# A change to a kernel

A Trainium2 kernel in Tile for eight cores. Each change is traced through the code before it is run; then its result is given, and at the end why.

## The inputs

From the reference program:

~~~python
kernel_name = 'mk_rec_standalone_d1_rec_5a0562'
def setup_float32(seed: int = 0):
    np.random.seed(seed)
    _w = jnp.asarray
    def _rec_inputs():
        import jax
        import jax.numpy as jnp
        _rk = jax.random.key(0)
        r_x = -0.000520686 + 1.00062 * jax.random.normal(jax.random.fold_in(_rk, 1), (1024, 64, 16), jnp.float32)
        return r_x
    r_x = _rec_inputs()
    def _L0_rec_setup():
        import jax, jax.numpy as jnp
        import numpy as np
        B, F, E = (2048, 64, 16)
        CROSS = [128, 128, 128]
        def _cin_forward(x, Ws, bs, fc_w, fc_b, split_half=True):
            x0 = x
            h = x
            xs = []
            n = len(Ws)
            for i in range(n):
                z = jnp.einsum('bfe,bge->bfge', x0, h)
                Bn, f0, fh, e = z.shape
                z = z.reshape(Bn, f0 * fh, e)
                y = jnp.einsum('oc,bce->boe', Ws[i], z) + bs[i][None, :, None]
                if split_half and i != n - 1:
                    half = y.shape[1] // 2
                    x_i, h = (y[:, :half, :], y[:, half:, :])
                else:
                    x_i, h = (y, y)
                xs.append(x_i)
            pooled = jnp.sum(jnp.concatenate(xs, axis=1), axis=2)
            return pooled @ fc_w.T + fc_b
        key = jax.random.key(0)
        ks = jax.random.split(key, 16)
        x = jax.random.normal(ks[0], (B, F, E), dtype=jnp.float32)
        prev = F
        ws, bs = ([], [])
        fc_in = 0
        for i, out_ch in enumerate(CROSS):
            in_ch = F * prev
            s = 1.0 / np.sqrt(in_ch)
            ws.append(jax.random.uniform(ks[1 + 2 * i], (out_ch, in_ch), jnp.float32, -s, s))
            bs.append(jax.random.uniform(ks[2 + 2 * i], (out_ch,), jnp.float32, -s, s))
            if i != len(CROSS) - 1:
                out_ch //= 2
            prev = out_ch
            fc_in += prev
        sfc = 1.0 / np.sqrt(fc_in)
        fc_w = jax.random.uniform(ks[10], (1, fc_in), jnp.float32, -sfc, sfc)
        fc_b = jax.random.uniform(ks[11], (1,), jnp.float32, -sfc, sfc)
        return {'x': x, 'W0': ws[0], 'b0': bs[0], 'W1': ws[1], 'b1': bs[1], 'W2': ws[2], 'b2': bs[2], 'fc_w': fc_w, 'fc_b': fc_b}
    _L0_rec_all = _L0_rec_setup()
    _L0_rec_in = {k: v for k, v in _L0_rec_all.items() if k in ('W0', 'b0', 'W1', 'b1', 'W2', 'b2', 'fc_w', 'fc_b', )}
    del _L0_rec_all
    return {
        "r_x": r_x,
        "L0_rec_W0": _L0_rec_in["W0"],
        "L0_rec_b0": _L0_rec_in["b0"],
        "L0_rec_W1": _L0_rec_in["W1"],
        "L0_rec_b1": _L0_rec_in["b1"],
        "L0_rec_W2": _L0_rec_in["W2"],
        "L0_rec_b2": _L0_rec_in["b2"],
        "L0_rec_fc_w": _L0_rec_in["fc_w"],
        "L0_rec_fc_b": _L0_rec_in["fc_b"],
    }
def setup_inputs():
    return {k: jnp.asarray(v).astype(jnp.bfloat16) for k, v in setup_float32(0).items()}
~~~

## The kernel

This version passes the check below.

~~~python
import numpy as np
import ml_dtypes
import concourse.bass as bass
from concourse import mybir
BF = mybir.dt.bfloat16
F32 = mybir.dt.float32
AF = mybir.ActivationFunctionType
ALU = mybir.AluOpType
P = 96
EG = [(0, 7), (7, 7), (14, 2)]
def input_shard_spec():
    return {"r_x": (("core_a", "core_b", "hbm"), None, None)}
def kernel(tc, ins, outs):
    nc = tc.nc
    x, W0d, W1d, W2d = ins["r_x"], ins["L0_rec_W0"], ins["L0_rec_W1"], ins["L0_rec_W2"]
    b0d, b1d, b2d = ins["L0_rec_b0"], ins["L0_rec_b1"], ins["L0_rec_b2"]
    fcw, fcb = ins["L0_rec_fc_w"], ins["L0_rec_fc_b"]
    eye = np.eye(128, dtype=np.float32)
    cst = np.zeros((128, 128 + 65), dtype=np.float32)
    cst[:, :128] = eye
    cst[64:, 128:192] = eye[:64, :64]
    cst_d = nc.inline_tensor(cst.astype(ml_dtypes.bfloat16), "consts")
    def diag(t, r0, r1, off):
        a = t[r0:r1].rearrange("p a b -> p (a b)")[:, 0:1]
        return bass.AP(a.tensor, a.offset + off, [list(a.ap[0]), [P + 1, 64]])
    with tc.sbuf_pool(name="s", bufs=1) as pool, tc.psum_pool(name="acc", bufs=1) as pacc, \
            tc.psum_pool(name="ring", bufs=3) as ring:
        cs = pool.tile([128, 193], BF, name="cs")
        nc.sync.dma_start(out=cs[:], in_=cst_d[:, :])
        ident = cs[:, 0:128]
        xt = pool.tile([128, 128, 16], BF, name="xt")
        nc.scalar.dma_start(out=xt[:, 0:64, :], in_=x[:, :, :])
        nc.sync.dma_start(out=xt[:, 64:128, :], in_=x[:, :, :])
        W2 = pool.tile([128, 4096], BF, name="W2")
        W0 = pool.tile([128, 64, 64], BF, name="W0")
        W1 = pool.tile([128, 4096], BF, name="W1")
        nc.scalar.dma_start(out=W0[:].rearrange("p a b -> p (a b)"), in_=W0d[:, :])
        nc.sync.dma_start(out=W2[:], in_=W2d[:, :])
        nc.scalar.dma_start(out=W1[:], in_=W1d[:, :])
        fcP = pool.tile([128, 2], BF, name="fcP")
        fc1 = pool.tile([64, 1], BF, name="fc1")
        bP = pool.tile([128, 3], BF, name="bP")
        fcbS = pool.tile([1, 1], BF, name="fcbS")
        crow = pool.tile([1, 7, 65], BF, name="crow")
        ones = pool.tile([1, 128], BF, name="ones")
        nc.gpsimd.dma_start(out=fcP[:], in_=fcw[0, :].rearrange("(a p) -> p a", p=128))
        nc.gpsimd.dma_start(out=fc1[:], in_=fcw[0, 64:128].rearrange("(p a) -> p a", a=1))
        for i, bd in enumerate((b0d, b1d, b2d)):
            nc.gpsimd.dma_start(out=bP[:, i:i + 1], in_=bd[:].rearrange("(p a) -> p a", a=1))
        nc.gpsimd.dma_start(out=fcbS[:], in_=fcb[:].rearrange("(p a) -> p a", a=1))
        b0r = b0d[64:128]
        nc.gpsimd.dma_start(out=crow[:, :, 0:64], in_=bass.AP(b0r.tensor, b0r.offset, [[1, 1], [0, 7], [1, 64]]))
        nc.vector.memset(ones[:], 1.0)
        RA = pool.tile([128, 65], BF, name="RA")
        RAh = pool.tile([128, 65], BF, name="RAh")
        idh = pool.tile([64, 64], BF, name="idh")
        nc.vector.tensor_copy(RA[:], cs[:, 128:193])
        nc.vector.tensor_copy(RA[0:64, 64:65], fcP[0:64, 0:1])
        nc.vector.tensor_scalar(RAh[:], RA[:], 0.5, None, ALU.mult)
        nc.vector.tensor_scalar(idh[:], cs[0:64, 0:64], 0.5, None, ALU.mult)
        RT = pool.tile([128, 97], BF, name="RT")
        nc.vector.memset(RT[:], 0.0)
        nc.vector.tensor_copy(RT[0:64, 96:97], fc1[:])
        WA = pool.tile([128, 17, 65], BF, name="WA")
        WT = pool.tile([128, 17, 64], BF, name="WT")
        nc.vector.memset(WA[64:128, 16, :], 0.0)
        XX = pool.tile([128, 2048], BF, name="XX")
        for h in range(2):
            ps = ring.tile([128, 8, 128], BF, name="r")
            for e in range(8):
                nc.tensor.transpose(ps[:, e, :], xt[:, :, 8 * h + e], ident)
            (nc.vector.tensor_copy if h == 0 else nc.scalar.copy)(
                XX[:, 1024 * h:1024 * h + 1024], ps[:].rearrange("p a b -> p (a b)"))
        G, B = {}, {0: XX}
        for kind, i in (("g", 1), ("b", 1), ("g", 2), ("b", 2), ("g", 3), ("b", 3), ("g", 4)):
            t = pool.tile([128, 2048], BF, name=f"{kind}{i}")
            top = 4 * i if kind == "g" else i
            bot = top + 16 if kind == "g" else i
            nc.sync.dma_start(out=t[0:64, :], in_=XX[top:top + 64, :])
            nc.scalar.dma_start(out=t[64:128, :], in_=XX[bot:bot + 64, :])
            (G if kind == "g" else B)[i] = t
        order = [(1, 0), (1, 1), (2, 0), (2, 1), (1, 2), (2, 2), (3, 0), (3, 1), (3, 2), (1, 3), (2, 3), (3, 3),
                 (4, 0), (4, 1), (4, 2), (4, 3)]
        z = []
        for c, (k, b) in enumerate(order):
            t = pool.tile([128, 2048], BF, name=f"z{c}")
            eng = nc.gpsimd if c in (2, 7, 11) else nc.vector
            eng.tensor_tensor(out=t[:], in0=G[k][:], in1=B[b][:], op=ALU.mult)
            z.append(t)
        t = pool.tile([128, 2048], BF, name="z16")
        nc.scalar.activation(t[0:64, :], XX[0:64, :], AF.Square)
        nc.gpsimd.tensor_copy(t[64:128, :], XX[64:128, :])
        z.append(t)
        W0r = pool.tile([128, 96, P], BF, name="W0r")
        nc.vector.tensor_copy(W0r[:, 0:64, 0:64], W0[:])
        nc.vector.tensor_copy(W0r[:, 0:64, 64:96], W0[:, :, 0:32])
        nc.vector.tensor_copy(W0r[:, 64:96, :], W0r[:, 0:32, :])
        def chunks(dst, src, r0, r1, rhs, rhsh, n, name):
            for c0 in range(0, 17, 7):
                cc = list(range(c0, min(c0 + 7, 17)))
                pw = ring.tile([128, 7, n], F32, name="r")
                for c in cc:
                    if c == 16:
                        nc.tensor.matmul(pw[0:64, c - c0, :], lhsT=diag(src, r0, r1, 0), rhs=rhs,
                                         start=True, stop=True, skip_group_check=True)
                        continue
                    k, b = order[c]
                    for h in range(2):
                        g = 4 * k + 16 * h
                        r = rhsh if g - b == 32 else rhs
                        o = pw[64 * h:64 * h + 64, c - c0, :]
                        nc.tensor.matmul(o, lhsT=diag(src, r0, r1, b * P + g), rhs=r, start=True, stop=False,
                                         skip_group_check=True)
                        nc.tensor.matmul(o, lhsT=diag(src, r0, r1, g * P + b), rhs=r, start=False, stop=True,
                                         skip_group_check=True)
                if cc[-1] == 16:
                    nc.scalar.copy(dst[:, c0:16, :], pw[:, 0:16 - c0, :])
                    nc.scalar.copy(dst[0:64, 16, :], pw[0:64, 16 - c0, :])
                else:
                    nc.scalar.copy(dst[:, c0:c0 + 7, :], pw[:])
        chunks(WA, W0r, 0, 128, RA[:], RAh[:], 65, "a")
        pv = ring.tile([128, 65], F32, name="r")
        for f in range(64):
            nc.tensor.matmul(pv[64:128, f:f + 1], lhsT=W2[:, 64 * f:64 * f + 64], rhs=fcP[:, 1:2],
                             start=True, stop=True, skip_group_check=True)
        nc.scalar.copy(RT[64:128, 0:64], pv[64:128, 0:64])
        nc.scalar.copy(RT[64:128, 64:96], pv[64:128, 0:32])
        pu = ring.tile([128, 2], F32, name="r")
        nc.tensor.matmul(pu[64:128, 0:1], lhsT=RT[64:128, 0:64], rhs=bP[64:128, 1:2], start=True, stop=True,
                         skip_group_check=True)
        nc.scalar.copy(WA[64:128, 16, 64:65], pu[64:128, 0:1])
        nc.tensor.matmul(pu[0:1, 1:2], lhsT=fcP[0:64, 0:1], rhs=bP[0:64, 0:1], start=True, stop=False,
                         skip_group_check=True)
        nc.tensor.matmul(pu[0:1, 1:2], lhsT=fc1[:], rhs=bP[0:64, 1:2], start=False, stop=False,
                         skip_group_check=True)
        nc.tensor.matmul(pu[0:1, 1:2], lhsT=fcP[:, 1:2], rhs=bP[:, 2:3], start=False, stop=True,
                         skip_group_check=True)
        cc_ = pool.tile([1, 1], F32, name="cc")
        nc.vector.scalar_tensor_tensor(out=cc_[:], in0=fcbS[:], scalar=1.0 / 16.0, in1=pu[0:1, 1:2],
                                       op0=ALU.mult, op1=ALU.add)
        nc.vector.tensor_copy(crow[:, :, 64], cc_[:].to_broadcast([1, 7]))
        Tb = pool.tile([64, 96, P], BF, name="Tb")
        V1T = pool.tile([64, 64], BF, name="V1T")
        for i, f0 in enumerate(range(0, 64, 5)):
            n = min(5, 64 - f0)
            pt = ring.tile([128, 5, 97], F32, name="r")
            for j in range(n):
                f = f0 + j
                nc.tensor.matmul(pt[0:64, j, :], lhsT=W1[:, 64 * f:64 * f + 64], rhs=RT[:], start=True, stop=True,
                                 skip_group_check=True)
            cp = nc.vector.tensor_copy if i % 2 else nc.scalar.copy
            cp(Tb[:, f0:f0 + n, :], pt[0:64, 0:n, 0:96])
            cp(V1T[:, f0:f0 + n], pt[0:64, 0:n, 96])
        nc.vector.tensor_copy(Tb[:, 64:96, :], Tb[:, 0:32, :])
        H = [pacc.tile([128, 7, 65], F32, name=f"H{i}") for i in range(3)]
        for c in range(17):
            for gi, (e0, ne) in enumerate(EG):
                for e in range(e0, e0 + ne):
                    nc.tensor.matmul(H[gi][:, e - e0, :], lhsT=z[c][:, 128 * e:128 * e + 128], rhs=WA[:, c, :],
                                     start=(c == 0 and e == e0), stop=False, skip_group_check=True)
        for gi, (e0, ne) in enumerate(EG):
            nc.tensor.matmul(H[gi][:, 0:ne, :], lhsT=ones[:], rhs=crow[:, 0:ne, :], start=False, stop=True,
                             skip_group_check=True)
        chunks(WT, Tb, 0, 64, cs[0:64, 0:64], idh[:], 64, "t")
        pv1 = ring.tile([128, 64], F32, name="r")
        nc.tensor.matmul(pv1[64:128, :], lhsT=V1T[:], rhs=cs[0:64, 0:64], start=True, stop=True)
        nc.scalar.copy(WT[64:128, 16, :], pv1[64:128, :])
        Gp = [pacc.tile([128, 8, 64], F32, name=f"Gp{i}") for i in range(2)]
        for c in range(17):
            for e in range(16):
                nc.tensor.matmul(Gp[e // 8][:, e % 8, :], lhsT=z[c][:, 128 * e:128 * e + 128], rhs=WT[:, c, :],
                                 start=(c == 0 and e % 8 == 0), stop=(c == 16), skip_group_check=True)
        HS = pool.tile([128, 16, 65], F32, name="HS")
        for gi, (e0, ne) in enumerate(EG):
            nc.scalar.copy(HS[:, e0:e0 + ne, :], H[gi][:, 0:ne, :])
        acc = pool.tile([128, 3], F32, name="accs")
        nc.vector.reduce_sum(acc[:, 0:1], HS[:, :, 64], axis=mybir.AxisListType.X)
        scr = pool.tile([128, 8, 64], F32, name="scr")
        for i in range(2):
            nc.vector.tensor_tensor(out=scr[:], in0=HS[:, 8 * i:8 * i + 8, 0:64], in1=Gp[i][:], op=ALU.mult)
            nc.vector.reduce_sum(acc[:, i + 1:i + 2], scr[:].rearrange("p a b -> p (a b)"), axis=mybir.AxisListType.X)
        res = pool.tile([128, 1], BF, name="res")
        resf = pool.tile([128, 1], F32, name="resf")
        nc.vector.reduce_sum(resf[:], acc[:], axis=mybir.AxisListType.X)
        nc.vector.tensor_copy(res[:], resf[:])
        pr = ring.tile([1, 128], F32, name="r")
        nc.tensor.matmul(pr[:], lhsT=res[:], rhs=ident, start=True, stop=True)
        mine = pool.tile([1, 128], BF, name="mine")
        every = pool.tile([1, 8, 128], BF, name="every")
        nc.vector.tensor_copy(mine[:], pr[:])
        with tc.collective(replica_groups=[list(range(8))], shared_outs=[every[:]], sems=1) as cc:
            (recv,) = cc.sems
            cc.remote_dma_broadcast_einops(every[:], mine[:], remote_sem=recv, repeat="R p f -> S p R f")
            cc.wait_inc(recv, 16, acquire=[every[:]])
        nc.sync.dma_start(out=outs[0][:, :].rearrange("(o n) c -> o (n c)", o=1), in_=every[:].rearrange("p a b -> p (a b)"))
~~~

## The check

Each version is built for the chip and then run in the instruction-level simulator with its race detector on. The run must end, and the outputs must be finite and agree with the reference within bounds. A version can fail by a data race, a semaphore race, a deadlock, NaN or inf, wrong values, a read of memory that it has not written, or a refusal by the build. The simulator fills memory that was never written with NaN and refuses most reads of bytes that still belong to an earlier tile. Tile gives a tile its slot at its first write; tiles of one tag take their slots in the order in which the code first writes them, while other ready work may be reordered; a deadlock over slots is found when the kernel is built. The race detector takes semaphore waits and drains, with what follows from them, as order. Queue order serves between TensorE's matmuls and transposes, except in the row-tile case below; on another engine it does not order a compute instruction's write after an earlier compute instruction's read, whatever the distance. It also counts as data races, when nothing orders them, two engines on one PSUM bank and 32-partition quadrant, reads included; two matmuls from different row tiles of one tiling mode into one bank and quadrant; and two Pool instructions in which different Q7 cores both read or both write the same 16 partitions, the cores being counted from each operand's start partition. A wait on an engine's compute instruction covers its earlier compute instructions. Most reads of SBUF or PSUM bytes last written under another tensor's name are refused, padding included.

## Change 1, to the kernel above

~~~diff
--- before.py
+++ after.py
@@ -6,189 +6,241 @@
 F32 = mybir.dt.float32
 AF = mybir.ActivationFunctionType
 ALU = mybir.AluOpType
-P = 96
+CORES = ("core_a", "core_b", "hbm")
+ALL = [list(range(8))]
+NR = 98
 EG = [(0, 7), (7, 7), (14, 2)]
 def input_shard_spec():
-    return {"r_x": (("core_a", "core_b", "hbm"), None, None)}
+    return {"r_x": (CORES, None, None), "L0_rec_W1": (None, CORES), "L0_rec_W2": (None, CORES)}
 def kernel(tc, ins, outs):
     nc = tc.nc
     x, W0d, W1d, W2d = ins["r_x"], ins["L0_rec_W0"], ins["L0_rec_W1"], ins["L0_rec_W2"]
     b0d, b1d, b2d = ins["L0_rec_b0"], ins["L0_rec_b1"], ins["L0_rec_b2"]
     fcw, fcb = ins["L0_rec_fc_w"], ins["L0_rec_fc_b"]
-    eye = np.eye(128, dtype=np.float32)
-    cst = np.zeros((128, 128 + 65), dtype=np.float32)
-    cst[:, :128] = eye
-    cst[64:, 128:192] = eye[:64, :64]
-    cst_d = nc.inline_tensor(cst.astype(ml_dtypes.bfloat16), "consts")
-    def diag(t, r0, r1, off):
-        a = t[r0:r1].rearrange("p a b -> p (a b)")[:, 0:1]
-        return bass.AP(a.tensor, a.offset + off, [list(a.ap[0]), [P + 1, 64]])
+    cst_d = nc.inline_tensor(np.eye(128, dtype=np.float32).astype(ml_dtypes.bfloat16), "consts")
+    cstf_d = nc.inline_tensor(np.eye(128, dtype=np.float32), "constf")
+    pv_ = nc.vector.partition_id()
+    ps_ = nc.sync.partition_id()
+    def col(d):
+        return d.rearrange("(p a) -> p a", a=1)
     with tc.sbuf_pool(name="s", bufs=1) as pool, tc.psum_pool(name="acc", bufs=1) as pacc, \
             tc.psum_pool(name="ring", bufs=3) as ring:
-        cs = pool.tile([128, 193], BF, name="cs")
-        nc.sync.dma_start(out=cs[:], in_=cst_d[:, :])
-        ident = cs[:, 0:128]
-        xt = pool.tile([128, 128, 16], BF, name="xt")
-        nc.scalar.dma_start(out=xt[:, 0:64, :], in_=x[:, :, :])
-        nc.sync.dma_start(out=xt[:, 64:128, :], in_=x[:, :, :])
-        W2 = pool.tile([128, 4096], BF, name="W2")
-        W0 = pool.tile([128, 64, 64], BF, name="W0")
-        W1 = pool.tile([128, 4096], BF, name="W1")
-        nc.scalar.dma_start(out=W0[:].rearrange("p a b -> p (a b)"), in_=W0d[:, :])
-        nc.sync.dma_start(out=W2[:], in_=W2d[:, :])
-        nc.scalar.dma_start(out=W1[:], in_=W1d[:, :])
-        fcP = pool.tile([128, 2], BF, name="fcP")
+        warm = pool.tile([128, 512], BF, name="warm")
+        nc.vector.memset(warm[:], 0.0)
+        fc2 = pool.tile([128, 1], BF, name="fc2")
+        W2 = pool.tile([128, 8, 64], BF, name="W2")
+        xt = pool.tile([128, 131, 16], BF, name="xt")
+        ident = pool.tile([128, 128], BF, name="ident")
+        identf = pool.tile([128, 128], F32, name="identf")
+        W1 = pool.tile([128, 8, 64], BF, name="W1")
+        An = pool.tile([64, NR * 64], BF, name="An")
+        W0t = pool.tile([64, 512], BF, name="W0t")
+        fc0 = pool.tile([64, 1], BF, name="fc0")
         fc1 = pool.tile([64, 1], BF, name="fc1")
         bP = pool.tile([128, 3], BF, name="bP")
-        fcbS = pool.tile([1, 1], BF, name="fcbS")
-        crow = pool.tile([1, 7, 65], BF, name="crow")
-        ones = pool.tile([1, 128], BF, name="ones")
-        nc.gpsimd.dma_start(out=fcP[:], in_=fcw[0, :].rearrange("(a p) -> p a", p=128))
-        nc.gpsimd.dma_start(out=fc1[:], in_=fcw[0, 64:128].rearrange("(p a) -> p a", a=1))
+        cc_ = pool.tile([1, 2], BF, name="cc")
+        KR = pool.tile([128, 129], BF, name="KR")
+        nc.gpsimd.memset(KR[:], 0.0)
+        nc.sync.dma_start(out=W2[:].rearrange("p a b -> p (a b)"), in_=W2d[:, :])
+        nc.scalar.dma_start(out=fc2[:], in_=col(fcw[0, 128:256]))
+        nc.sync.dma_start(out=xt[:, 0:64, :], in_=x[:, :, :])
+        nc.scalar.dma_start(out=ident[:], in_=cst_d[:, :])
+        nc.scalar.dma_start(out=W1[:].rearrange("p a b -> p (a b)"), in_=W1d[:, :])
+        nc.sync.dma_start(out=An[:, 0:4096], in_=W0d[64:128, :])
+        nc.scalar.dma_start(out=fc1[:], in_=col(fcw[0, 64:128]))
+        nc.scalar.dma_start(out=fc0[:], in_=col(fcw[0, 0:64]))
+        nc.sync.dma_start(out=W0t[:], in_=W0d[0:64, bass.ds(ps_ * 512, 512)])
         for i, bd in enumerate((b0d, b1d, b2d)):
-            nc.gpsimd.dma_start(out=bP[:, i:i + 1], in_=bd[:].rearrange("(p a) -> p a", a=1))
-        nc.gpsimd.dma_start(out=fcbS[:], in_=fcb[:].rearrange("(p a) -> p a", a=1))
-        b0r = b0d[64:128]
-        nc.gpsimd.dma_start(out=crow[:, :, 0:64], in_=bass.AP(b0r.tensor, b0r.offset, [[1, 1], [0, 7], [1, 64]]))
-        nc.vector.memset(ones[:], 1.0)
-        RA = pool.tile([128, 65], BF, name="RA")
-        RAh = pool.tile([128, 65], BF, name="RAh")
-        idh = pool.tile([64, 64], BF, name="idh")
-        nc.vector.tensor_copy(RA[:], cs[:, 128:193])
-        nc.vector.tensor_copy(RA[0:64, 64:65], fcP[0:64, 0:1])
-        nc.vector.tensor_scalar(RAh[:], RA[:], 0.5, None, ALU.mult)
-        nc.vector.tensor_scalar(idh[:], cs[0:64, 0:64], 0.5, None, ALU.mult)
-        RT = pool.tile([128, 97], BF, name="RT")
-        nc.vector.memset(RT[:], 0.0)
-        nc.vector.tensor_copy(RT[0:64, 96:97], fc1[:])
-        WA = pool.tile([128, 17, 65], BF, name="WA")
-        WT = pool.tile([128, 17, 64], BF, name="WT")
-        nc.vector.memset(WA[64:128, 16, :], 0.0)
-        XX = pool.tile([128, 2048], BF, name="XX")
-        for h in range(2):
-            ps = ring.tile([128, 8, 128], BF, name="r")
-            for e in range(8):
-                nc.tensor.transpose(ps[:, e, :], xt[:, :, 8 * h + e], ident)
-            (nc.vector.tensor_copy if h == 0 else nc.scalar.copy)(
-                XX[:, 1024 * h:1024 * h + 1024], ps[:].rearrange("p a b -> p (a b)"))
-        G, B = {}, {0: XX}
-        for kind, i in (("g", 1), ("b", 1), ("g", 2), ("b", 2), ("g", 3), ("b", 3), ("g", 4)):
-            t = pool.tile([128, 2048], BF, name=f"{kind}{i}")
-            top = 4 * i if kind == "g" else i
-            bot = top + 16 if kind == "g" else i
-            nc.sync.dma_start(out=t[0:64, :], in_=XX[top:top + 64, :])
-            nc.scalar.dma_start(out=t[64:128, :], in_=XX[bot:bot + 64, :])
-            (G if kind == "g" else B)[i] = t
-        order = [(1, 0), (1, 1), (2, 0), (2, 1), (1, 2), (2, 2), (3, 0), (3, 1), (3, 2), (1, 3), (2, 3), (3, 3),
-                 (4, 0), (4, 1), (4, 2), (4, 3)]
-        z = []
-        for c, (k, b) in enumerate(order):
-            t = pool.tile([128, 2048], BF, name=f"z{c}")
-            eng = nc.gpsimd if c in (2, 7, 11) else nc.vector
-            eng.tensor_tensor(out=t[:], in0=G[k][:], in1=B[b][:], op=ALU.mult)
-            z.append(t)
-        t = pool.tile([128, 2048], BF, name="z16")
-        nc.scalar.activation(t[0:64, :], XX[0:64, :], AF.Square)
-        nc.gpsimd.tensor_copy(t[64:128, :], XX[64:128, :])
-        z.append(t)
-        W0r = pool.tile([128, 96, P], BF, name="W0r")
-        nc.vector.tensor_copy(W0r[:, 0:64, 0:64], W0[:])
-        nc.vector.tensor_copy(W0r[:, 0:64, 64:96], W0[:, :, 0:32])
-        nc.vector.tensor_copy(W0r[:, 64:96, :], W0r[:, 0:32, :])
-        def chunks(dst, src, r0, r1, rhs, rhsh, n, name):
-            for c0 in range(0, 17, 7):
-                cc = list(range(c0, min(c0 + 7, 17)))
-                pw = ring.tile([128, 7, n], F32, name="r")
-                for c in cc:
-                    if c == 16:
-                        nc.tensor.matmul(pw[0:64, c - c0, :], lhsT=diag(src, r0, r1, 0), rhs=rhs,
-                                         start=True, stop=True, skip_group_check=True)
-                        continue
-                    k, b = order[c]
-                    for h in range(2):
-                        g = 4 * k + 16 * h
-                        r = rhsh if g - b == 32 else rhs
-                        o = pw[64 * h:64 * h + 64, c - c0, :]
-                        nc.tensor.matmul(o, lhsT=diag(src, r0, r1, b * P + g), rhs=r, start=True, stop=False,
-                                         skip_group_check=True)
-                        nc.tensor.matmul(o, lhsT=diag(src, r0, r1, g * P + b), rhs=r, start=False, stop=True,
-                                         skip_group_check=True)
-                if cc[-1] == 16:
-                    nc.scalar.copy(dst[:, c0:16, :], pw[:, 0:16 - c0, :])
-                    nc.scalar.copy(dst[0:64, 16, :], pw[0:64, 16 - c0, :])
-                else:
-                    nc.scalar.copy(dst[:, c0:c0 + 7, :], pw[:])
-        chunks(WA, W0r, 0, 128, RA[:], RAh[:], 65, "a")
-        pv = ring.tile([128, 65], F32, name="r")
-        for f in range(64):
-            nc.tensor.matmul(pv[64:128, f:f + 1], lhsT=W2[:, 64 * f:64 * f + 64], rhs=fcP[:, 1:2],
-                             start=True, stop=True, skip_group_check=True)
-        nc.scalar.copy(RT[64:128, 0:64], pv[64:128, 0:64])
-        nc.scalar.copy(RT[64:128, 64:96], pv[64:128, 0:32])
-        pu = ring.tile([128, 2], F32, name="r")
-        nc.tensor.matmul(pu[64:128, 0:1], lhsT=RT[64:128, 0:64], rhs=bP[64:128, 1:2], start=True, stop=True,
+            nc.sync.dma_start(out=bP[:, i:i + 1], in_=col(bd[:]))
+        nc.sync.dma_start(out=cc_[:, 0:1], in_=col(fcb[:]))
+        nc.sync.dma_start(out=KR[96:97, 0:64], in_=b0d[64:128].rearrange("(a p) -> a p", a=1))
+        nc.sync.dma_start(out=identf[:], in_=cstf_d[:, :])
+        def heat(n):
+            pw = ring.tile([128, 512], F32, name="r")
+            for _ in range(n):
+                nc.tensor.matmul(pw[:], lhsT=warm[:, 0:128], rhs=warm[:], start=True, stop=True, skip_group_check=True)
+        heat(6)
+        pv = ring.tile([128, 8], F32, name="r")
+        for j in range(8):
+            nc.tensor.matmul(pv[64:128, j:j + 1], lhsT=W2[:, j, :], rhs=fc2[:], start=True, stop=True, skip_group_check=True)
+        v2m = pool.tile([128, 8], BF, name="v2m")
+        nc.scalar.copy(v2m[64:128, :], pv[64:128, :])
+        V2 = pool.tile([128, 64], BF, name="V2")
+        with tc.collective(replica_groups=ALL, shared_outs=[V2[64:128, :]], sems=1) as cc:
+            (recv,) = cc.sems
+            cc.remote_dma_broadcast_einops(V2[64:128, :].rearrange("p (r f) -> p r f", f=8), v2m[64:128, :],
+                                           remote_sem=recv, repeat="R p f -> S p R f")
+            cc.wait_inc(recv, 16, acquire=[V2[64:128, :]])
+        nc.vector.tensor_copy(xt[:, 64:128, :], xt[:, 0:64, :])
+        nc.vector.tensor_copy(xt[:, 128:131, :], xt[:, 0:3, :])
+        xg = pool.tile([128, 128, 16], BF, name="xg")
+        nc.vector.tensor_copy(xg[:, 0:64, :], xt[:, 4:68, :])
+        nc.vector.tensor_copy(xg[:, 64:128, :], xt[:, 20:84, :])
+        def tr(name, src, b, engs):
+            t = pool.tile([128, 2048], BF, name=name)
+            for h in range(2):
+                ps = ring.tile([128, 8, 128], BF, name="r")
+                for e in range(8):
+                    nc.tensor.transpose(ps[:, e, :], src[:, b:b + 128, 8 * h + e], ident[:])
+                engs[h](t[:, 1024 * h:1024 * h + 1024], ps[:].rearrange("p a b -> p (a b)"))
+            return t
+        VC, AC = nc.vector.tensor_copy, nc.scalar.copy
+        G, B = {}, {}
+        B[0] = XX = tr("XX", xt, 0, (AC, VC))
+        G[1] = tr("g1", xg, 0, (AC, VC))
+        for i in (2, 3, 4):
+            t = pool.tile([128, 2048], BF, name=f"g{i}")
+            nc.sync.dma_start(out=t[0:64, :], in_=XX[4 * i:4 * i + 64, :])
+            nc.sync.dma_start(out=t[64:128, :], in_=XX[4 * i + 16:4 * i + 80, :])
+            G[i] = t
+        z = {}
+        def prod(k, b, eng=None):
+            t = pool.tile([128, 2048], BF, name=f"z{4 * k - 4 + b}")
+            n = 96 if (k, b) == (4, 0) else 128
+            if n == 96:
+                nc.gpsimd.memset(t[96:128, :], 1.0)
+            (eng or nc.vector).tensor_tensor(out=t[0:n, :], in0=G[k][0:n, :], in1=B[b][0:n, :], op=ALU.mult)
+            z[4 * k - 4 + b] = t
+        kv = 1 + pv_ // 2
+        bv = (pv_ % 2) * 2
+        def pick(src, m, name):
+            S = pool.tile([m, 2, 2, 96], BF, name=name)
+            def ap(t, off, dims, n):
+                a = t[:, bass.ds(off, 1)] if not isinstance(off, int) else t[:, off:off + 1]
+                return bass.AP(a.tensor, a.offset, [list(a.ap[0])] + dims)
+            Sf = S[:].rearrange("p a b c -> p (a b c)")
+            nc.vector.tensor_tensor(
+                out=S[:, :, :, 0:64],
+                in0=ap(src, kv * 256 + bv, [[1024, 2], [1, 2], [65, 64]], 0),
+                in1=ap(src, bv * 64 + kv * 4, [[16, 2], [64, 2], [65, 64]], 0), op=ALU.add)
+            for h, n in ((0, 16), (1, 32)):
+                nc.vector.tensor_tensor(
+                    out=ap(Sf, 192 * h + 64 - 16 * h - kv * 4, [[96, 2], [1, n]], 0),
+                    in0=ap(src, 4160 - 16 * h - kv * 4 + bv, [[1, 2], [65, n]], 0),
+                    in1=ap(src, 4096 - 1024 * h - kv * 256 + bv * 64, [[64, 2], [65, n]], 0), op=ALU.add)
+            for j in range(2):
+                nc.vector.tensor_tensor(
+                    out=ap(Sf, 96 * j + 64 - j - bv, [[192, 2], [1, 3]], 0),
+                    in0=ap(src, kv * 256 - bv * 64 - 64 * j, [[1024, 2], [65, 3]], 0),
+                    in1=ap(src, kv * 4 - bv - j, [[16, 2], [65, 3]], 0), op=ALU.add)
+            return S
+        def turn(S, m, name):
+            pw = ring.tile([128, 2, m], F32, name="r")
+            for h in range(2):
+                for j in range(2):
+                    nc.tensor.matmul(pw[64 * h:64 * h + 64, j, :], lhsT=S[:, h, j, 0:64], rhs=ident[0:m, 0:m],
+                                     start=True, stop=True, skip_group_check=True)
+            t = pool.tile([128, 2, m], BF, name=name)
+            AC(t[:], pw[:])
+            return t
+        def diag0(src, m):
+            a = src[0:m, 0:1]
+            return bass.AP(a.tensor, a.offset, [list(a.ap[0]), [65, 64]])
+        VC(An[:, 4096:], An[:, 0:NR * 64 - 4096])
+        SA = pick(An, 64, "SA")
+        am = turn(SA, 64, "am")
+        WA = pool.tile([128, 17, 64], BF, name="WA")
+        WT = pool.tile([128, 17, 65], BF, name="WT")
+        nc.gpsimd.memset(WA[64:128, 16, :], 0.0)
+        v1m = pool.tile([64, 8], BF, name="v1m")
+        pv1 = ring.tile([64, 8], F32, name="r")
+        for j in range(8):
+            nc.tensor.matmul(pv1[:, j:j + 1], lhsT=W1[0:64, j, :], rhs=fc1[:], start=True, stop=True, skip_group_check=True)
+        AC(v1m[:], pv1[:])
+        pt = ring.tile([65, 8, 64], F32, name="r")
+        nc.tensor.matmul(pt[64:65, :, :], lhsT=fc0[:], rhs=W0t[:], start=True, stop=True, skip_group_check=True)
+        for j in range(8):
+            nc.tensor.matmul(pt[0:64, j, :], lhsT=W1[64:128, j, :], rhs=V2[64:128, :], start=True,
+                             stop=True, skip_group_check=True)
+        tm = pool.tile([65, 512], BF, name="tm")
+        AC(tm[:], pt[:].rearrange("p a b -> p (a b)"))
+        Tn = pool.tile([65, NR * 64], BF, name="Tn")
+        V1 = pool.tile([64, 64], BF, name="V1")
+        with tc.collective(replica_groups=ALL, shared_outs=[Tn[:, 0:4096], V1[:], WA[:, 0:16, :]], sems=2) as cc:
+            r0, r1 = cc.sems
+            cc.remote_dma_broadcast_einops(V1[:].rearrange("p (r f) -> p r f", f=8), v1m[:], remote_sem=r0,
+                                           repeat="R p f -> S p R f")
+            cc.remote_dma_broadcast_einops(Tn[:, 0:4096].rearrange("p (r f) -> p r f", f=512), tm[:], remote_sem=r0,
+                                           repeat="R p f -> S p R f")
+            cc.remote_dma_broadcast_einops(WA[:, 0:16, :].rearrange("p (r j) g -> p r (j g)", j=2),
+                                           am[:].rearrange("p j g -> p (j g)"), remote_sem=r1,
+                                           repeat="R p f -> S p R f")
+            cc.wait_inc(r0, 32, acquire=[Tn[:, 0:4096], V1[:]])
+            cc.wait_inc(r1, 16, acquire=[WA[:, 0:16, :]])
+        for i in (1, 2, 3):
+            B[i] = tr(f"b{i}", xt, i, (AC, AC))
+            if i == 1:
+                prod(1, 0)
+        prod(1, 1)
+        prod(2, 0)
+        prod(2, 1)
+        z[16] = z16 = pool.tile([128, 2048], BF, name="z16")
+        nc.scalar.activation(z16[0:64, :], XX[0:64, :], AF.Square)
+        AC(z16[64:128, :], XX[64:128, :])
+        pw = ring.tile([128, 64], F32, name="r")
+        nc.tensor.matmul(pw[0:64, :], lhsT=diag0(An, 64), rhs=ident[0:64, 0:64], start=True, stop=True)
+        AC(WA[0:64, 16, :], pw[0:64, :])
+        VC(Tn[:, 4096:], Tn[:, 0:NR * 64 - 4096])
+        ST = pick(Tn, 65, "ST")
+        tmine = turn(ST, 65, "tmine")
+        with tc.collective(replica_groups=ALL, shared_outs=[WT[:, 0:16, :]], sems=1) as cc:
+            (recv,) = cc.sems
+            cc.remote_dma_broadcast_einops(WT[:, 0:16, :].rearrange("p (r j) g -> p r (j g)", j=2),
+                                           tmine[:].rearrange("p j g -> p (j g)"), remote_sem=recv,
+                                           repeat="R p f -> S p R f")
+            cc.wait_inc(recv, 16, acquire=[WT[:, 0:16, :]])
+        pw = ring.tile([128, 68], F32, name="r")
+        nc.tensor.matmul(pw[0:64, 0:65], lhsT=diag0(Tn, 65), rhs=ident[0:65, 0:65], start=True, stop=True,
                          skip_group_check=True)
-        nc.scalar.copy(WA[64:128, 16, 64:65], pu[64:128, 0:1])
-        nc.tensor.matmul(pu[0:1, 1:2], lhsT=fcP[0:64, 0:1], rhs=bP[0:64, 0:1], start=True, stop=False,
+        nc.tensor.matmul(pw[64:128, 0:64], lhsT=V1[:], rhs=ident[0:64, 0:64], start=True, stop=True,
                          skip_group_check=True)
-        nc.tensor.matmul(pu[0:1, 1:2], lhsT=fc1[:], rhs=bP[0:64, 1:2], start=False, stop=False,
+        nc.tensor.matmul(pw[64:128, 64:65], lhsT=V2[64:128, :], rhs=bP[64:128, 1:2], start=True, stop=True,
                          skip_group_check=True)
-        nc.tensor.matmul(pu[0:1, 1:2], lhsT=fcP[:, 1:2], rhs=bP[:, 2:3], start=False, stop=True,
-                         skip_group_check=True)
-        cc_ = pool.tile([1, 1], F32, name="cc")
-        nc.vector.scalar_tensor_tensor(out=cc_[:], in0=fcbS[:], scalar=1.0 / 16.0, in1=pu[0:1, 1:2],
+        for i, (lo, bi, n) in enumerate(((fc0, 0, 64), (fc1, 1, 64), (fc2, 2, 128))):
+            nc.tensor.matmul(pw[0:1, 66:67], lhsT=lo[:], rhs=bP[0:n, bi:bi + 1], start=(i == 0), stop=(i == 2),
+                             skip_group_check=True)
+        AC(WT[:, 16, :], pw[:, 0:65])
+        nc.vector.scalar_tensor_tensor(out=cc_[:, 1:2], in0=cc_[:, 0:1], scalar=1.0 / 16.0, in1=pw[0:1, 66:67],
                                        op0=ALU.mult, op1=ALU.add)
-        nc.vector.tensor_copy(crow[:, :, 64], cc_[:].to_broadcast([1, 7]))
-        Tb = pool.tile([64, 96, P], BF, name="Tb")
-        V1T = pool.tile([64, 64], BF, name="V1T")
-        for i, f0 in enumerate(range(0, 64, 5)):
-            n = min(5, 64 - f0)
-            pt = ring.tile([128, 5, 97], F32, name="r")
-            for j in range(n):
-                f = f0 + j
-                nc.tensor.matmul(pt[0:64, j, :], lhsT=W1[:, 64 * f:64 * f + 64], rhs=RT[:], start=True, stop=True,
-                                 skip_group_check=True)
-            cp = nc.vector.tensor_copy if i % 2 else nc.scalar.copy
-            cp(Tb[:, f0:f0 + n, :], pt[0:64, 0:n, 0:96])
-            cp(V1T[:, f0:f0 + n], pt[0:64, 0:n, 96])
-        nc.vector.tensor_copy(Tb[:, 64:96, :], Tb[:, 0:32, :])
-        H = [pacc.tile([128, 7, 65], F32, name=f"H{i}") for i in range(3)]
-        for c in range(17):
-            for gi, (e0, ne) in enumerate(EG):
-                for e in range(e0, e0 + ne):
-                    nc.tensor.matmul(H[gi][:, e - e0, :], lhsT=z[c][:, 128 * e:128 * e + 128], rhs=WA[:, c, :],
-                                     start=(c == 0 and e == e0), stop=False, skip_group_check=True)
-        for gi, (e0, ne) in enumerate(EG):
-            nc.tensor.matmul(H[gi][:, 0:ne, :], lhsT=ones[:], rhs=crow[:, 0:ne, :], start=False, stop=True,
-                             skip_group_check=True)
-        chunks(WT, Tb, 0, 64, cs[0:64, 0:64], idh[:], 64, "t")
-        pv1 = ring.tile([128, 64], F32, name="r")
-        nc.tensor.matmul(pv1[64:128, :], lhsT=V1T[:], rhs=cs[0:64, 0:64], start=True, stop=True)
-        nc.scalar.copy(WT[64:128, 16, :], pv1[64:128, :])
-        Gp = [pacc.tile([128, 8, 64], F32, name=f"Gp{i}") for i in range(2)]
-        for c in range(17):
+        nc.vector.tensor_copy(KR[96:97, 128:129], cc_[:, 1:2])
+        AC(WA[96:128, 12, :], KR[96:128, 0:64])
+        AC(WT[96:128, 12, :], KR[96:128, 64:129])
+        for k, b, eng in ((1, 2, 0), (2, 2, 0), (1, 3, 0), (2, 3, 0), (3, 0, 0), (4, 2, 1), (3, 1, 0), (3, 2, 0),
+                          (3, 3, 0), (4, 3, 1), (4, 0, 0), (4, 1, 0)):
+            prod(k, b, nc.gpsimd if eng else None)
+        H = [pacc.tile([128, 8, 64], F32, name=f"H{i}") for i in range(2)]
+        Gp = [pacc.tile([128, 7, 65], F32, name=f"Gp{i}") for i in range(3)]
+        def formA(c, first, last):
             for e in range(16):
-                nc.tensor.matmul(Gp[e // 8][:, e % 8, :], lhsT=z[c][:, 128 * e:128 * e + 128], rhs=WT[:, c, :],
-                                 start=(c == 0 and e % 8 == 0), stop=(c == 16), skip_group_check=True)
+                nc.tensor.matmul(H[e // 8][:, e % 8, :], lhsT=z[c][:, 128 * e:128 * e + 128], rhs=WA[:, c, :],
+                                 start=(first and e % 8 == 0), stop=last, skip_group_check=True)
+        def formT(c, first, last):
+            for e in range(16):
+                nc.tensor.matmul(Gp[e // 7][:, e % 7, :], lhsT=z[c][:, 128 * e:128 * e + 128], rhs=WT[:, c, :],
+                                 start=(first and e % 7 == 0), stop=last, skip_group_check=True)
+        order = [0, 1, 4, 5, 16, 2, 6, 3, 7, 8, 9, 10, 11, 14, 12, 13, 15]
+        lag = 6
+        for i in range(17 + lag):
+            if i < 17:
+                formA(order[i], i == 0, i == 16)
+            if i >= lag:
+                formT(order[i - lag], i == lag, i == 16 + lag)
         HS = pool.tile([128, 16, 65], F32, name="HS")
-        for gi, (e0, ne) in enumerate(EG):
-            nc.scalar.copy(HS[:, e0:e0 + ne, :], H[gi][:, 0:ne, :])
+        nc.gpsimd.memset(HS[:, :, 64:65], 1.0)
+        for i in range(2):
+            AC(HS[:, 8 * i:8 * i + 8, 0:64], H[i][:])
         acc = pool.tile([128, 3], F32, name="accs")
-        nc.vector.reduce_sum(acc[:, 0:1], HS[:, :, 64], axis=mybir.AxisListType.X)
-        scr = pool.tile([128, 8, 64], F32, name="scr")
-        for i in range(2):
-            nc.vector.tensor_tensor(out=scr[:], in0=HS[:, 8 * i:8 * i + 8, 0:64], in1=Gp[i][:], op=ALU.mult)
-            nc.vector.reduce_sum(acc[:, i + 1:i + 2], scr[:].rearrange("p a b -> p (a b)"), axis=mybir.AxisListType.X)
-        res = pool.tile([128, 1], BF, name="res")
-        resf = pool.tile([128, 1], F32, name="resf")
-        nc.vector.reduce_sum(resf[:], acc[:], axis=mybir.AxisListType.X)
-        nc.vector.tensor_copy(res[:], resf[:])
+        scr = pool.tile([128, 7, 65], F32, name="scr")
+        for i, (e0, n) in enumerate(EG):
+            nc.vector.tensor_tensor_reduce(out=scr[:, 0:n, :], in0=HS[:, e0:e0 + n, :], in1=Gp[i][:, 0:n, :], scale=1.0,
+                                           scalar=0.0, op0=ALU.mult, op1=ALU.add, accum_out=acc[:, i:i + 1])
         pr = ring.tile([1, 128], F32, name="r")
-        nc.tensor.matmul(pr[:], lhsT=res[:], rhs=ident, start=True, stop=True)
+        for i in range(3):
+            nc.tensor.matmul(pr[:], lhsT=acc[:, i:i + 1], rhs=identf[:], start=(i == 0), stop=(i == 2))
         mine = pool.tile([1, 128], BF, name="mine")
         every = pool.tile([1, 8, 128], BF, name="every")
         nc.vector.tensor_copy(mine[:], pr[:])
-        with tc.collective(replica_groups=[list(range(8))], shared_outs=[every[:]], sems=1) as cc:
+        with tc.collective(replica_groups=ALL, shared_outs=[every[:]], sems=1) as cc:
             (recv,) = cc.sems
             cc.remote_dma_broadcast_einops(every[:], mine[:], remote_sem=recv, repeat="R p f -> S p R f")
             cc.wait_inc(recv, 16, acquire=[every[:]])
~~~

### Trace

**Step 1. Inventory, in diff order.**
- Header: `NR = 98`, and W1, W2 become column-sharded to [128, 512] per core.
- Constants: a bf16 and an fp32 identity, plus partition-id registers.
- Loads: W2, fc2, xt (131 rows), W1, An (6272 columns), W0t, biases, KR row 96.
- `heat`, and `pv` [128, 8]; collective 1 gathers V2[64:128].
- `xt` wrap copies, `xg`, `tr` (PE transposes through ring), XX, g1, and three DMA-built g tiles.
- `prod`: chunk (4, 0) is cut to 96 rows with ones below.
- `pick`/`turn`: register-offset diagonal sums and a transpose through ring.
- `pv1`, `pt`; collective 2 (V1, Tn, WA) on two semaphores; collective 3 (WT).
- A ring tile `pw` [128, 68] takes four kinds of matmul; then KR constants.
- H (2 banks), Gp (3 banks), lagged loops, fused reductions, fp32 final matmul.

**Step 2. PSUM space.** `heat` uses 512 × 4 = 2048 bytes, one bank. `pt` is 8 × 64 × 4 = 2048 bytes. The ring takes 3 banks. H is 8 × 64 × 4 = 2048 bytes twice, and Gp is 7 × 65 × 4 = 1820 bytes three times: 5 banks. 3 + 5 = 8, so all eight banks are used and none exceeded.

**Step 3. Offsets in `pick`.** kv runs 1..4 and bv is 0 or 2. For core 7, kv = 4 and bv = 2. The first `in0` ends at 4·256 + 2 + 1024 + 1 + 65·63 = 6146, below 98·64 = 6272. For core 0, h = 0, the second write covers columns 60..75, inside the 96-wide row. For core 7, h = 1 it starts at 192 + 48 − 16 = 224, which is column 32, and ends at column 63. The third `in0` has its smallest start for a bv = 2 core at core 1: 256 − 128 − 64 = 64, so it is not negative.
Values: with g = 4kv + 16h and b = bv + j, the main sum reads A[g+f, b+f] + A[b+f, g+f]. The second handles f = 64−g+t from wrapped rows. The third, written last, handles f = 64−b+t and reads row g−b+t, column t. These are the wrapped pairs. Columns 0..63, which `turn` reads, are all written.

**Step 4. Chunk numbering.** Core r fills slots 2r and 2r+1. Core 5 has kv = 3, bv = 2, hence 4·3 − 4 + 2 = 10 = 2·5. This agrees with `z[4 * k - 4 + b]`. The former halving applied only where g − b = 32, namely (4, 0), h = 1. Now rows 96..127 of z12 are ones, and WA/WT rows there are replaced from KR, so each of those 32 pairs counts once. Row 96 carries b0 times the constant column 128; KR's other rows were zeroed by `nc.gpsimd.memset(KR[:], 0.0)`.

**Step 5. Collective counts.** r0 receives two broadcasts of 16, and `cc.wait_inc(r0, 32, ...)` waits for both. r1 receives one and waits for 16. Partial increments cannot meet the full total of 32.

**Step 6. Row tiles in `pv1` and `pt`.** `pv1` uses W1[0:64], row tile 0, in its own bank. In `pt`, the fc0 matmul contracts partitions 0..63 and writes partition 64, quadrant 2. The W1[64:128] matmuls contract partitions 64..127 and write partitions 0..63, quadrants 0 and 1. Different row tiles share a bank here, yet no quadrant.

**Step 7. Row tiles in the late `pw`.** Does the same separation hold here? The lines are:
`nc.tensor.matmul(pw[64:128, 0:64], lhsT=V1[:], rhs=ident[0:64, 0:64], ...)`
`nc.tensor.matmul(pw[64:128, 64:65], lhsT=V2[64:128, :], rhs=bP[64:128, 1:2], ...)`
V1 is a [64, 64] tile on partitions 0..63, so K = 64, M = 64: tile position (0, 64). V2 is on partitions 64..127, also K = 64, M = 64: tile position (64, 64). The mode is the same, 64 × 64, but the row tiles differ. Both outputs lie on partitions 64..127 of one 272-byte tile, so in one bank, quadrants 2 and 3. Columns 0..63 and 64 are disjoint, but the Trainium skill's PSUM page says collisions go by bank and quadrant, and that software must order writes from different row tiles.

**Step 8. Is there an order between them?** No wait stands between the two lines, both are on TensorE, and neither reads the other's output. Tile serialises same-bank pairs of two engines, but leaves two TensorE instructions to queue order, and queue order does not serve across row tiles. V1 arrives by the r0 wait and V2 by collective 1's `recv`; those waits precede the matmuls and do not make one matmul wait for the other's completion. The evacuation `AC(WT[:, 16, :], pw[:, 0:65])` waits for both, and so comes after the overlap. If other matmuls stand between the two, that is still only queue order. The suspicion stands.

In the removed code, `pu` had RT[64:128] (row tile 64) writing partitions 64..127, and the row-0 matmuls writing partition 0. The V1T matmul had its own tile `pv1`. Merging them into one `pw` is what creates the pair.

**Step 9. Other writers of `pw`.** `diag0(Tn, 65)` spans 65 rows, hence the full-row mode, and writes quadrants 0 and 1. The fc0/fc1 matmuls are row tile 0 with M = 1 in quadrant 0, and fc2 spans all rows. No further different-row-tile pair of one mode appears in those quadrants. The start flags in quadrants 2 and 3 clear only bits, and nothing accumulates there.

**Step 10. Remaining places.** `tensor_tensor_reduce` takes one input from PSUM, which is legal. HS column 64 is written by the gpsimd memset before the reductions read it. `acc` and `identf` are both fp32. GpSimd products read SBUF only. How the builder treats register offsets inside hand-built access patterns is not shown by the printed lines; no refusal follows from them.

**Step 11. Weighing.** Indices, semaphore totals, bank count and the arithmetic hold. The one fault is the V1/V2 pair in the late `pw`: two row tiles of the 64 × 64 mode, one bank, quadrants 2 and 3, nothing but queue order. It does not depend on the order chosen. The forecast is a data race reported on that tile.

Verdict before the run: it fails with a data race (chance of passing: 8 in 100).

### Result

The version failed with a data race.

~~~text
concourse.bass_interp.WorkerRaceCondition: Worker process crashed during simulation: 1 (exit code 1), 2 (exit code 1), 5 (exit code 1), 6 (exit code 1), 7 (exit code 1)
Worker 1 raised bass_rust.PsumBankConflict: PSUM bank conflict (core 0): PE WRITE(r_362) and the earlier PE WRITE(r_362) both use PSUM bank 6, partitions 64-95, and nothing orders them: the earlier instruction is PE instruction #258 and engine PE is only synchronized with PE instructions through #230. PSUM collision: two Tensor Engine matmuls from different row tiles (stationary operands at SBUF partitions 0 and 64, tiling mode 64x64) write the same PSUM bank quadrant (partitions 64-127 and 64-127) without ordering. The PE array runs different row tiles of one tiling mode concurrently; on trn2 [cut]
Prior Instruction I-364 :  PE Matmult out=[dt.float32@r_362_set+4352:[[68, 64], [1, 64]]] in=[dt.bfloat16@ident_112_set:[[128, 64], [1, 64]], dt.bfloat16@V1_259_set:[[64, 64], [1, 64]]] start_tensor_calc=True stop_tensor_calc=True tile_size=(64, 64) tile_position=(0, 64) ldweights=False  layer=timed_kernel
Current Instruction I-365 :  PE Matmult wait:S[DMAHW2_88]>=32 out=[dt.float32@r_362_set+4416:[[68, 64], [1, 1]]] in=[dt.bfloat16@bP_119_set+193:[[3, 64], [1, 1]], dt.bfloat16@V2_156_set+4096:[[64, 64], [1, 64]]] start_tensor_calc=True stop_tensor_calc=True tile_size=(64, 64) tile_position=(64, 64) ldweights=False  layer=timed_kernel
Prior Instruction Traceback:
File "kernel.py", line 195, in kernel
nc.tensor.matmul(pw[64:128, 0:64], lhsT=V1[:], rhs=ident[0:64, 0:64], start=True, stop=True,
Current Instruction Traceback:
File "kernel.py", line 197, in kernel
~~~

## Trying a fix

Step 7 found this fault: I-364 (V1, tile position (0, 64)) and I-365 (V2, (64, 64)) write bank 6, quadrants 2 and 3, of one `pw`. The message is cut after "on trn2". The V2 product needs its own bank; step 9 found no other such pair.

~~~diff
--- before.py
+++ after.py
@@ -195,10 +195,13 @@
         nc.tensor.matmul(pw[64:128, 0:64], lhsT=V1[:], rhs=ident[0:64, 0:64], start=True, stop=True,
                          skip_group_check=True)
-        nc.tensor.matmul(pw[64:128, 64:65], lhsT=V2[64:128, :], rhs=bP[64:128, 1:2], start=True, stop=True,
+        pu = ring.tile([128, 1], F32, name="r")
+        nc.tensor.matmul(pu[64:128, 0:1], lhsT=V2[64:128, :], rhs=bP[64:128, 1:2], start=True, stop=True,
                          skip_group_check=True)
         for i, (lo, bi, n) in enumerate(((fc0, 0, 64), (fc1, 1, 64), (fc2, 2, 128))):
             nc.tensor.matmul(pw[0:1, 66:67], lhsT=lo[:], rhs=bP[0:n, bi:bi + 1], start=(i == 0), stop=(i == 2),
                              skip_group_check=True)
-        AC(WT[:, 16, :], pw[:, 0:65])
+        AC(WT[0:64, 16, :], pw[0:64, 0:65])
+        AC(WT[64:128, 16, 0:64], pw[64:128, 0:64])
+        AC(WT[64:128, 16, 64:65], pu[64:128, 0:1])
         nc.vector.scalar_tensor_tensor(out=cc_[:, 1:2], in0=cc_[:, 0:1], scalar=1.0 / 16.0, in1=pw[0:1, 66:67],
                                        op0=ALU.mult, op1=ALU.add)
~~~

Two live ring tiles never share a bank, so row tiles 0 and 64 now write different banks. The three copies fill all 65 columns of WT slot 16 from written bytes only. The ring has three slots, and only `pw` and `pu` are live together here, so the bank total stays at eight and no slot deadlock is expected. The remaining risk is a later fault that the first stop hid, in the lagged loops or the fused reductions. Chance of passing: 77 in 100.

The patched version passed the check.

The pass confirms that a bank of its own for the V2 product closes the race; the patched version was not run on a chip. The patch cures the fault and gives up only the shared evacuation: one copy becomes three. The forecast's "only `pw` and `pu` are live together here" is too strong: the last `turn` tile may still await its copy in the third slot. That copy waits for neither tile.

## Why change 1 failed

The Trainium skill's PSUM page decides it: matmuls from different row tiles of one mode must not write one bank and quadrant unordered, disjoint columns or not. Before the change, separate ring tiles `pu` and `pv1` kept the corresponding products apart.

The hazard is real on a chip: that page measures error 1004, or silently wrong sums for very narrow outputs. The failing version was not run on a chip.

The trace in hindsight. The forecast was right. Steps 7 and 8 decided it, and both hold.

One sentence of step 4 is false: row 96 does not carry b0 times column 128. KR's columns 0 to 63 put `b0d[64:128]` into row 96 of `WA[:, 12, :]`, column 128 puts the constant into row 96 of `WT[:, 12, :]`, and each is multiplied by the ones in row 96 of z12, in its own sum. Step 5 says that `cc.wait_inc(r0, 32, ...)` waits, but the call only declares the count: this core's later reads and writes of the buffers in `acquire=` wait for it. The forecast rests on neither sentence.

Step 10 left the builder's handling of register offsets open. The failing version was built and simulated up to the race, and the patched version, which leaves `pick` alone, passes, so that doubt is settled for the check.

To carry over. When small matmul outputs are merged into one PSUM tile, list for each matmul the partitions of its stationary operand and of its output. Two row tiles of one mode that write the same bank and quadrant need separate banks, separate quadrants, or a wait or an explicit drain between them, even at disjoint columns.
